# Reordering of the last two Strassen products, and of the sums and activations that follow them, in the gated feed-forward loop

A Trainium2 kernel in raw Bass, reviewed for correctness before it was run.

## The reference

~~~python
import numpy as np
import jax
import jax.numpy as jnp
def _softmax(x, axis=-1):
    return jax.nn.softmax(x, axis=axis)
def _gelu(x):
    return jax.nn.gelu(x, approximate=True)
def _silu(x):
    return jax.nn.silu(x)
def _sigmoid(x):
    return jax.nn.sigmoid(x)
def _layernorm(x, axis=-1, eps=1e-05):
    m = jnp.mean(x, axis=axis, keepdims=True)
    v = jnp.var(x, axis=axis, keepdims=True)
    return (x - m) / jnp.sqrt(v + eps)
def _scatter_add(tgt, idx, src, axis=0):
    return tgt.at[idx].add(src)
def _segment_sum(src, seg, n):
    return jax.ops.segment_sum(src, seg, n)
kernel_name = 'mk_flamingo_gated_d1_seqx_r4_7e32c1'
def setup_inputs(seed: int=0):
    np.random.seed(seed)
    _w = jnp.asarray
    def _rec_inputs():
        import jax
        import jax.numpy as jnp
        _rk = jax.random.key(seed)
        x = -0.0005207 + 1.001 * jax.random.normal(jax.random.fold_in(_rk, 1), (8, 256, 512), jnp.float32)
        _lenS = 256 - jax.random.randint(jax.random.fold_in(_rk, 7), (8,), 0, max(1, 256 // 4) + 1, jnp.int32)
        _lenS2 = 256 - jax.random.randint(jax.random.fold_in(_rk, 8), (8,), 0, max(1, 256 // 4) + 1, jnp.int32)
        _ctx_2048P = jax.random.normal(jax.random.fold_in(_rk, 12), (8, 16, 512), jnp.float32)
        _ctx_2048c = jax.random.dirichlet(jax.random.fold_in(_rk, 512), 0.3 * jnp.ones((16,), jnp.float32), (8, 256))
        _ctx_2048t = jnp.einsum('bsk,bkd->bsd', _ctx_2048c, _ctx_2048P)
        _ctx_2048t = _ctx_2048t * jax.lax.rsqrt(jnp.mean(jnp.square(_ctx_2048t)) + 1e-12) * 0.953939
        ctx_2048 = -5.72187e-05 + 0.999849 * (_ctx_2048t + 0.3 * jax.random.normal(jax.random.fold_in(_rk, 612), (8, 256, 512), jnp.float32))
        _validS = jnp.arange(256)[None, :] < _lenS[:, None]
        _validS2 = jnp.arange(256)[None, :] < _lenS2[:, None]
        _causal = jnp.tril(jnp.ones((256, 256), dtype=bool))
        mask_BxSx4224_bf0 = jnp.logical_not(jnp.ones((8, 256, 1056), dtype=bool))
        _g = jax.random.normal(jax.random.fold_in(_rk, 9001), (2, 1), jnp.float32)
        _g = jnp.sign(_g) * jnp.maximum(jnp.abs(_g), 1.0) + (_g == 0) * 1.0
        g_xattn = _g[0]
        g_ffn = _g[1]
        return (x, ctx_2048, mask_BxSx4224_bf0, g_xattn, g_ffn)
    x, ctx_2048, mask_BxSx4224_bf0, g_xattn, g_ffn = _rec_inputs()
    def _L0_xattn_setup():
        import jax, jax.numpy as jnp
        import numpy as np
        import math
        DIM = 512
        B, Q_LEN, KV_LEN = (8, 128, 1024)
        key = jax.random.key(seed)
        ks = jax.random.split(key, 8)
        x = jax.random.normal(ks[0], (B, Q_LEN, DIM), dtype=jnp.float32)
        mask = jnp.zeros((B, Q_LEN, KV_LEN + Q_LEN), dtype=bool)
        k_cache = jax.random.normal(ks[1], (B, KV_LEN, DIM), dtype=jnp.float32)
        v_cache = jax.random.normal(ks[2], (B, KV_LEN, DIM), dtype=jnp.float32)
        scale = 1.0 / math.sqrt(DIM)
        wq = jax.random.normal(ks[3], (DIM, DIM), dtype=jnp.float32) * scale
        wk = jax.random.normal(ks[4], (DIM, DIM), dtype=jnp.float32) * scale
        wv = jax.random.normal(ks[5], (DIM, DIM), dtype=jnp.float32) * scale
        wo = jax.random.normal(ks[6], (DIM, DIM), dtype=jnp.float32) * scale
        return {'x': x, 'mask': mask, 'k_cache': k_cache, 'v_cache': v_cache, 'wq': wq, 'wk': wk, 'wv': wv, 'wo': wo}
    _L0_xattn_all = _L0_xattn_setup()
    _L0_xattn_in = {k: v for k, v in _L0_xattn_all.items() if k in ('wq', 'wk', 'wv', 'wo')}
    del _L0_xattn_all
    def _L0_ffn_setup():
        import jax, jax.numpy as jnp
        import numpy as np
        TOP_K = 8
        NEG_INF = -1000000000.0
        key = jax.random.key(seed)
        ks = jax.random.split(key, 6)
        B, S, H, I, E, G, GS = (1, 512, 512, 352, 64, 8, 8)
        sc = 0.02
        return {'hidden_states': jax.random.normal(ks[0], (B, S, H), jnp.float32), 'gate_w': jax.random.normal(ks[1], (E, H), jnp.float32) * sc, 'mask_up_w': jax.random.normal(ks[2], (G, H, GS), jnp.float32) * sc, 'gate_proj_w': jax.random.normal(ks[3], (G, I, H), jnp.float32) * sc, 'up_proj_w': jax.random.normal(ks[4], (G, I, H), jnp.float32) * sc, 'down_proj_w': jax.random.normal(ks[5], (G, H, I), jnp.float32) * sc, 'inv_map': jnp.arange(G * GS, dtype=jnp.int64).reshape(G, GS)}
    _L0_ffn_all = _L0_ffn_setup()
    _L0_ffn_in = {k: v for k, v in _L0_ffn_all.items() if k in ('gate_w', 'mask_up_w', 'gate_proj_w', 'up_proj_w', 'down_proj_w', 'inv_map')}
    del _L0_ffn_all
    return {'x': x, 'ctx_2048': ctx_2048, 'mask_BxSx4224_bf0': mask_BxSx4224_bf0, 'g_xattn': g_xattn, 'g_ffn': g_ffn, 'L0_xattn_wq': _L0_xattn_in['wq'], 'L0_xattn_wk': _L0_xattn_in['wk'], 'L0_xattn_wv': _L0_xattn_in['wv'], 'L0_xattn_wo': _L0_xattn_in['wo'], 'L0_ffn_gate_w': _L0_ffn_in['gate_w'], 'L0_ffn_mask_up_w': _L0_ffn_in['mask_up_w'], 'L0_ffn_gate_proj_w': _L0_ffn_in['gate_proj_w'], 'L0_ffn_up_proj_w': _L0_ffn_in['up_proj_w'], 'L0_ffn_down_proj_w': _L0_ffn_in['down_proj_w'], 'L0_ffn_inv_map': _L0_ffn_in['inv_map']}
def reference(x, ctx_2048, mask_BxSx4224_bf0, g_xattn, g_ffn, L0_xattn_wq, L0_xattn_wk, L0_xattn_wv, L0_xattn_wo, L0_ffn_gate_w, L0_ffn_mask_up_w, L0_ffn_gate_proj_w, L0_ffn_up_proj_w, L0_ffn_down_proj_w, L0_ffn_inv_map):
    import jax
    import jax.numpy as jnp
    def _L0_xattn_ref(x, mask, k_cache, v_cache, wq, wk, wv, wo):
        import jax, jax.numpy as jnp
        import numpy as np
        import math
        DIM = 512
        B, Q_LEN, KV_LEN = (8, 128, 1024)
        q = jnp.einsum('bsd,ed->bse', x, wq)
        k_new = jnp.einsum('bsd,ed->bse', x, wk)
        v_new = jnp.einsum('bsd,ed->bse', x, wv)
        k = jnp.concatenate([k_cache, k_new], axis=1)
        v = jnp.concatenate([v_cache, v_new], axis=1)
        scale = 1.0 / math.sqrt(q.shape[-1])
        scores = jnp.einsum('bqd,bkd->bqk', q, k) * scale
        attn = jax.nn.softmax(scores, axis=-1)
        out = jnp.einsum('bqk,bkd->bqd', attn, v)
        return jnp.einsum('bqd,ed->bqe', out, wo)
    def _L0_ffn_ref(hidden_states, gate_w, mask_up_w, gate_proj_w, up_proj_w, down_proj_w, inv_map):
        import jax, jax.numpy as jnp
        import numpy as np
        TOP_K = 8
        NEG_INF = -1000000000.0
        B, S, H = hidden_states.shape
        x = hidden_states.reshape(-1, H)
        N = x.shape[0]
        E = gate_w.shape[0]
        scores = jax.nn.softmax(x @ gate_w.T, axis=-1)
        topk_w, topk_idx = jax.lax.top_k(scores, TOP_K)
        w_e = jnp.zeros((N, E), x.dtype).at[jnp.arange(N)[:, None], topk_idx].add(topk_w)
        flat = w_e[:, inv_map]
        scalar = flat.sum(-1)
        soft = jax.nn.softmax(jnp.where(flat == 0, NEG_INF, flat), axis=-1)
        xg = x[:, None, :] + jnp.einsum('ngi,ghi->ngh', soft, mask_up_w)
        g = jnp.einsum('ngh,gih->ngi', xg, gate_proj_w)
        u = jnp.einsum('ngh,gih->ngi', xg, up_proj_w)
        a = jax.nn.silu(g) * u
        d = jnp.einsum('ngi,ghi->ngh', a, down_proj_w)
        y = jnp.einsum('ng,ngh->nh', scalar, d)
        return y.reshape(B, S, H)
    x = x + jnp.tanh(g_xattn[0]) * _L0_xattn_ref(_layernorm(x, axis=-1), mask_BxSx4224_bf0, ctx_2048, ctx_2048, L0_xattn_wq, L0_xattn_wk, L0_xattn_wv, L0_xattn_wo)
    x = x + jnp.tanh(g_ffn[0]) * _L0_ffn_ref(_layernorm(x, axis=-1), L0_ffn_gate_w, L0_ffn_mask_up_w, L0_ffn_gate_proj_w, L0_ffn_up_proj_w, L0_ffn_down_proj_w, L0_ffn_inv_map)
    return x
_drawn_inputs = setup_inputs
def setup_inputs(seed=0):
    import zlib
    import numpy as np
    out = dict(_drawn_inputs(seed))
    spreads = {}
    factors = {'L0_ffn_gate_w': 8.0,
     'L0_ffn_mask_up_w': 8.0,
     'L0_ffn_gate_proj_w': 7.238,
     'L0_ffn_up_proj_w': 7.29,
     'L0_ffn_down_proj_w': 7.099}
    for name, (base, spread) in spreads.items():
        noise = np.random.default_rng([zlib.crc32(name.encode()), seed]).standard_normal(out[name].shape)
        drawn = base * np.exp(spread * noise) if base else spread * noise
        out[name] = jnp.asarray(drawn.astype(out[name].dtype))
    for name, factor in factors.items():
        out[name] = (out[name] * factor).astype(out[name].dtype)
    return out
~~~

## The kernel before

This version passed the check below.

Parts that the change does not touch are left out, as marked.

~~~python
from contextlib import ExitStack
import concourse.bass as bass
from concourse import mybir
ALU = mybir.AluOpType
ACT = mybir.ActivationFunctionType
AX = mybir.AxisListType
F32 = mybir.dt.float32
F32R = mybir.dt.float32r
I32 = mybir.dt.int32
P = 128
B, S, D = 8, 256, 512
DT = D // P
ST = S // P
NT = B * ST
N = B * S
KEYS = 2 * S
KT = KEYS // P
BANK = 512
E, G, GS, INNER = 64, 8, 8, 352
HALF_E = E // 2
HALF_G = G // 2
PAIRS = G * INNER // P // 2
PASSES = 2
TOKENS = N // PASSES
UNITS = PASSES * PAIRS
QUADS = 2 * UNITS
UNIT_TILES = TOKENS // P
WARM_UP = 36
SLICE = P // HALF_G
STACK = 4 * HALF_E
A_HI, A_LO, A_REST, A_HI_2 = (slice(i * HALF_E, (i + 1) * HALF_E) for i in range(4))
W_G0, W_S2, W_U0, W_S1, W_G1, W_S3, W_U1, W_S4 = range(8)
GROUP_A, GROUP_B, GROUP_C = slice(0, 3), slice(3, 6), slice(6, 8)
GROUP_A_LATER = slice(0, 2)
T1, T4, T3, T2, X00, X10, X11 = range(7)
GATE, UP, DIFF = range(3)
SUM_1, SUM_2, SUM_3, ACTED = range(4)
SCALE = float(D) ** -0.5
EPS = 1e-5
NEG_INF = -1e9
RSQRT_SEED = float(0x5F3759DF)
REFINE = 2
CUBIC = 0.375 ** 0.5
NORM_STEPS = 4 + 4 * REFINE
ROUTE_STEPS = (1, 5, 6)
ORDER = (X00, T2, X10, T1, T3, T4, X11)
HOMES = (0, 3, 1, 4, 2, 5, 6)
ROUTED_ON_ODD = (4, 5, 6, 8, 9, 10, 13, 18)
PIECE = P
PIECES = 4
def f32(ap):
    return ap.bitcast(F32)
def early_tiles(q):
    return 0 if q <= 2 or q == QUADS - 1 else 2
def soon_sum(q):
    return q in (12, 13)
def late_sum(q):
    return 2 <= q < QUADS - 1 and q + 1 not in ROUTED_ON_ODD and not soon_sum(q)
def split_products(hi_l, lo_l, hi_r, lo_r, tiles):
    return [pair for k in tiles for pair in
            ((lo_l(k), hi_r(k)), (hi_l(k), lo_r(k)), (hi_l(k), hi_r(k)))]
def accumulate(nc, out, pairs):
    for n, (stationary, moving) in enumerate(pairs):
        last = nc.tensor.matmul(out, stationary, moving, start=n == 0, stop=n == len(pairs) - 1)
    return last
class Steps:
    def __init__(self, engine, semaphore, per_turn):
        self.engine, self.semaphore, self.per_turn = engine, semaphore, per_turn
    def begin(self, turn):
        self.before, self.n = turn * self.per_turn, 0
    def __call__(self, instruction):
        self.n += 1
        instruction.then_inc(self.semaphore, 1)
        self.engine.wait_ge(self.semaphore, self.before + self.n)
    def end(self):
        assert self.n == self.per_turn
class Parts:
    def __init__(self, b=None):
        self.first = b == 0
        self.second = b == 1
        self.next = b is None or b + 1 < B
        self.back = b is None or b >= 1
        self.route = b is None or b >= 2
        self.stack = b is None or b >= 3
class Quad:
    def __init__(self, q):
        self.q = q
        self.u, self.j = divmod(q, 2)
        self.s, self.p = divmod(self.u, PAIRS)
        self.set = q % 2
        self.begins_pass = self.p == 0 and self.j == 0
        self.first_pass = self.s == 0
def layer_program(nc, x, ctx_nat, ctx_t, w_qkvo, w_gate_up, w_down, mask_up, gate_t, inv_map, gains, out):
    with ExitStack() as stack:
        def sem(name):
            return stack.enter_context(nc.semaphore(name))
# ... lines 97 to 253 left out
        BANKS = ((2, 3, 0), (1, 4, 5))
        bank = [stack.enter_context(nc.psum_tensor(f"bank{i}", [P, BANK], F32)) for i in range(8)]
        x2h_dram = nc.dram_tensor("x2h", (P, DT, N), F32, kind="Internal").ap()
        x2l_dram = nc.dram_tensor("x2l", (P, DT, N), F32, kind="Internal").ap()
        x2_dram = nc.dram_tensor("x2", (P, DT, N), F32, kind="Internal").ap()
        th_dram = nc.dram_tensor("token_sums_h", (P, 4, 2, N // 2), F32, kind="Internal").ap()
        tl_dram = nc.dram_tensor("token_sums_l", (P, 4, 2, N // 2), F32, kind="Internal").ap()
        soft_dram = nc.dram_tensor("soft_stacks", (STACK, 2, N), F32, kind="Internal").ap()
        scal_dram = nc.dram_tensor("scals", (NT, 2 * HALF_G, P), F32, kind="Internal").ap()
        a_dram = nc.dram_tensor("a_stacks", (2 * PAIRS, STACK, 3 * P), F32, kind="Internal").ap()
# ... lines 264 to 304 left out
        s_p5 = sem("product5_read")
        s_m1, s_m6, s_m2, s_m5, s_c11, s_m7, s_m4, s_m3 = map(
            sem, ("m1_ready", "m6_ready", "m2_ready", "m5_ready", "c11_ready", "m7_ready", "m4_ready", "m3_ready"))
        s_s1, s_s2, s_s3, s_c22, s_c21, s_c12 = map(
            sem, ("sum1_done", "sum2_done", "sum3_done", "c22_done", "c21_done", "c12_done"))
        s_silu_0, s_silu_1, s_prod, s_act = map(sem, ("silu0_done", "silu1_done", "prod_done", "act_ready"))
        s_at_hi, s_at_lo = sem("at_hi_done"), sem("at_lo_done")
        s_down, s_res = sem("down_ready"), sem("residual_done")
# ... lines 313 to 328 left out
        def _(sp):
# ... lines 330 to 424 left out
                sp.dma_start(f32(soft_t[:, j]).rearrange("p c n -> p (c n)"),
                             soft_dram[:, j, s * TOKENS:(s + 1) * TOKENS]).then_inc(s_soft_in[j], 16)
            def load_scalars(s, j):
                for g in range(HALF_G):
                    row = scal_dram[s * UNIT_TILES:(s + 1) * UNIT_TILES, HALF_G * j + g].unsqueeze(0)
                    sp.dma_start(scalars[g * SLICE:(g + 1) * SLICE, j].rearrange("p c (t n) -> p (c t) n", n=P),
                                 row.broadcast_to([SLICE, UNIT_TILES, P])).then_inc(s_scal_in[j], 16)
            sp.wait_ge(s_kc_lo, B)
            sp.wait_ge(s_vc_lo, B)
            load_weights(quads[1])
            store_soft(B - 4)
            sp.wait_ge(s_v, NT)
            for order in range(4, 7):
                load_block(0, order)
            sp.wait_ge(s_scores, NT)
            load_weights(quads[2])
            sp.wait_ge(s_o, NT)
            sp.wait_ge(s_soft_out, 16 * (B - 3))
            for j in range(2):
                load_soft(0, j)
            sp.wait_ge(s_y, NT)
            sp.wait_ge(s_scal_out, 16 * (B - 3))
            for j in range(2):
                load_scalars(0, j)
            for quad in quads:
                q, u, j = quad.q, quad.u, quad.j
                if q == 2:
                    store_x2(B - 1, x2r_hi, x2r_lo)
                if 1 <= q < QUADS - 2:
                    sp.wait_ge(s_fw_lo, 3 * q + 3)
                    load_weights(quads[q + 2])
                if q + 1 < QUADS and not quads[q + 1].first_pass:
                    after = quads[q + 1]
                    sp.wait_ge(s_m3, q)
                    sp.dma_start(f32(a_stack[:, after.j]).rearrange("p m r -> p (m r)"),
                                 a_dram[2 * after.p + after.j]).then_inc(s_a_in[after.j], 16)
                if j == 1:
                    if u == 0:
                        sp.wait_ge(s_o, NT)
                    else:
                        sp.wait_ge(s_wd_lo, 2 * u)
                    sp.dma_start(wd_raw[:], w_down[quad.p]).then_inc(s_wd_in, 16)
                if q == 0:
                    store_x2(B - 2, x2r_hi, x2r_lo)
                if q == 5:
                    store_scalars(B - 3)
                if q == 8:
                    store_soft(B - 3)
                if q == 9:
                    store_scalars(B - 2)
                if q == 14:
                    store_soft(B - 2)
                    store_scalars(B - 1)
                if q == 19:
                    store_soft(B - 1)
                if q == 21:
                    for order, read in enumerate((s_m1, s_m6)):
                        sp.wait_ge(read, q + 1)
                        load_block(1, order + 1)
                if quad.first_pass:
                    sp.wait_ge(s_a_st, q + 1)
                    sp.dma_start(a_dram[q], f32(a_stack[:, j]).rearrange("p m r -> p (m r)")).then_inc(s_a_out[j], 16)
                if q in (11, 13, 15, 17):
                    if q == 11:
                        sp.wait_ge(s_flat, B)
                    load_piece(PIECES + (q - 11) // 2)
                if q in (12, 14, 16, 18):
                    store_piece(PIECES + (q - 12) // 2)
                if q == 20:
# ... lines 494 to 498 left out
                if q == 21:
                    sp.wait_ge(s_m3, q)
                    load_soft(1, 0)
                    for order, read in enumerate((s_m2, s_p5, s_m7, s_m4)):
                        sp.wait_ge(read, q + 1)
                        load_block(1, order + 3)
# ... lines 505 to 524 left out
        def _(pool):
# ... lines 526 to 548 left out
            def weight_sums(quad):
                raw = raw_of(quad)
                pool.wait_ge(s_w_in[quad.q % 2], 16 * (quad.q // 2 + 1))
                nc.gpsimd.tensor_tensor(raw[:, W_S1], raw[:, W_U0], raw[:, W_U1], ALU.add).then_inc(s_sums, 1)
                nc.gpsimd.tensor_tensor(raw[:, W_S3], raw[:, W_G0], raw[:, W_U0], ALU.subtract).then_inc(s_sums, 1)
                pool.wait_ge(s_sums, 4 * quad.q + 1)
# ... lines 555 to 640 left out
        def _(eng):
# ... lines 642 to 656 left out
            def out_hi(b, stored=None):
                if stored is not None:
                    eng.wait_ge(s_x2_out, 32 * stored)
                for j in range(2):
# ... lines 661 to 700 left out
            def iteration(b, part):
# ... lines 702 to 717 left out
                key_hi(1)
                if not part.first:
                    context_keys_hi(b)
                if part.stack:
# ... lines 722 to 731 left out
                if part.stack:
                    soft_t_copy(b - 3)
                if not part.first:
                    context_values_hi(b)
                if part.route:
                    token_exp(r)
                for t in range(ST):
                    hi_of(s_v, s_v_hi, 2 * b + t + 1, v_hi[:, ST + t, :], bank[6 + t][:])
                if not part.next:
                    for n, group in enumerate((GROUP_A, GROUP_B, GROUP_C)):
                        weight_high(quads[0], n, group)
# ... lines 743 to 753 left out
                if part.route:
                    weights_copy(r)
                if part.next and not part.first:
                    norm_hi(b + 1)
                if b in (5, 6):
# ... lines 759 to 770 left out
            for b in range(B):
                iteration(b, Parts(b))
                if b == 1:
                    eng.wait_ge(s_mu, 16)
                    for copied in (A_HI, A_LO, A_HI_2):
                        nc.scalar.copy(mu[:, :, :, copied], mu_raw[:]).then_inc(s_mu_hi, 1)
            def act_high(quad, c):
                q, u, j = quad.q, quad.u, quad.j
                hi, _ = at_block(u, j, c)
# ... lines 780 to 800 left out
            def exponentials(tokens=None, groups=None):
                nc.scalar.preload_act_table(ACT.Exp)
                if tokens is not None:
                    token_exp(tokens)
                if groups is not None:
                    soft_exp(groups)
                nc.scalar.preload_act_table(ACT.Silu)
            nc.scalar.preload_act_table(ACT.Silu)
            def first_sum(quad):
                q = quad.q
# ... lines 811 to 814 left out
            for quad in quads:
                q, u, s = quad.q, quad.u, quad.s
                sums = tmp[quad.set]
                psum_a = bank[BANKS[quad.set][0]]
                after = quads[q + 1] if q + 1 < QUADS else None
# ... lines 820 to 823 left out
                if q >= 3:
                    act_high(quads[q - 1], 1)
                if q == 2:
                    logits_copy(B - 1)
# ... lines 828 to 852 left out
                if q == 16:
                    eng.wait_ge(s_soft_out, 16 * (B - 1))
                    soft_copies(B - 1)
                if q == 18:
                    soft_t_copy(B - 1)
                if q in (12, 14, 16, 18):
                    piece_high(PIECES + (q - 12) // 2)
                if after:
                    eng.wait_ge(s_m2, q + 1)
                    if q == 1:
                        eng.wait_ge(s_a, q + 1)
                    weight_high(after, 0, group_a(after))
                if q == 0:
                    late_x2_hi(B - 2, 4)
                    x2_whole(B - 2, 4)
                    eng.wait_ge(s_m7, q + 1)
                    weight_high(after, 1, GROUP_B)
                eng.wait_ge(s_c11, q + 1)
                if q >= 2:
                    eng.wait_ge(s_at_lo, 2 * q - 3)
                nc.scalar.activation(sums[:, ACTED], psum_a[:], ACT.Silu).then_inc(s_silu_0, 1)
                if q == 2:
                    act_high(quads[1], 1)
                if after and q >= 1:
                    eng.wait_ge(s_m7, q + 1)
                    weight_high(after, 1, GROUP_B)
                if q == 0:
                    first_sum(after)
                if q == 1:
                    eng.wait_ge(s_x2_out, 32 * (B - 1))
                    late_x2_hi(B - 1, 6)
                    act_high(quads[0], 1)
                    eng.wait_ge(s_x2_raw_out, 16 * (B - 1))
                    x2_whole(B - 1, 6)
                if q == QUADS - 1:
                    down_weights(UNITS - 1)
                if after:
                    eng.wait_ge(s_m3, q + 1)
                    weight_high(after, 2, GROUP_C)
                if quad.j == 1:
                    act_high(quad, 0)
                eng.wait_ge(s_c12, q + 1)
                nc.scalar.activation(sums[:, SUM_2], sums[:, SUM_2], ACT.Silu).then_inc(s_silu_1, 1)
                if quad.j == 0:
                    act_high(quad, 0)
            act_high(quads[-1], 1)
        @block.vector
        def _(dve):
            norm_steps = [0]
            def apart():
                nc.vector.tensor_copy(scrap[:], ident[:, 0:1])
            def step(ins):
                norm_steps[0] += 1
                ins.then_inc(s_norm, 1)
                dve.wait_ge(s_norm, norm_steps[0])
            def rsqrt_of_variance(step, variance, y, width):
                v, z, bits = var_eps[:, 0:width], newton[:, 0:width], seed[:, 0:width]
                w = bits.bitcast(F32)
                step(nc.vector.tensor_scalar(v, variance, EPS, None, ALU.add))
                step(nc.vector.tensor_scalar(bits, v.bitcast(I32), 1, None, ALU.logical_shift_right))
                step(nc.vector.tensor_scalar(y.bitcast(I32), bits, -1.0, RSQRT_SEED, ALU.mult, ALU.add))
                for _ in range(REFINE):
                    step(nc.vector.tensor_tensor(z, y, y, ALU.mult))
                    step(nc.vector.scalar_tensor_tensor(out=z, in0=z, scalar=CUBIC, in1=v, op0=ALU.mult, op1=ALU.mult))
                    step(nc.vector.scalar_tensor_tensor(out=w, in0=z, scalar=1.25 / CUBIC, in1=z, op0=ALU.subtract, op1=ALU.mult))
                    step(nc.vector.scalar_tensor_tensor(out=y, in0=w, scalar=1.875, in1=y, op0=ALU.add, op1=ALU.mult))
            def norm_stats(t0, t1):
                for t in range(t0, t1):
                    if t < ST:
                        dve.wait_ge(s_x0[t], 16)
                    last = nc.vector.bn_stats(stats_x[:, t, :], xres[:, t, :])
                step(last)
                for t in range(t0, t1):
                    last = nc.vector.bn_aggr(mv[:, t, :], stats_x[:, t, :])
                step(last)
                rsqrt_of_variance(step, mv[:, t0:t1, 1], rstd[:, t0:t1], t1 - t0)
            def norm_apply(b):
                for t in range(ST):
                    n = ST * b + t
# ... lines 932 to 946 left out
            def residual(b, t, first=4):
# ... lines 948 to 950 left out
                nc.vector.scalar_tensor_tensor(out=row, in0=bank[first + t][:], scalar=out_coef[:, t:t + 1], in1=row,
                                               op0=ALU.mult, op1=ALU.add).then_inc(s_x1, 1)
                dve.wait_ge(s_x1, n + 1)
                apart()
# ... lines 955 to 980 left out
            def route_top(r):
                route = route_step[1]
                route.begin(r)
                dve.wait_ge(s_exp_tok, r + 1)
                route(nc.vector.tensor_reduce(tok_sum[:], prob[:], AX.X, ALU.add))
                route(nc.vector.reciprocal(tok_inv[:], tok_sum[:]))
                route(nc.vector.tensor_tensor(prob[:], prob[:], per_row(tok_inv[:], E), ALU.mult))
# ... lines 988 to 1001 left out
            def route_groups(r):
# ... lines 1003 to 1005 left out
                route(nc.vector.tensor_scalar(soft, flat, 0.0, NEG_INF, ALU.is_equal, ALU.mult))
                route(nc.vector.tensor_tensor(soft, soft, flat, ALU.add))
                route(nc.vector.tensor_reduce(grp_max[:], soft_group, AX.X, ALU.max))
                nc.vector.tensor_tensor(soft_group, soft_group, per_row(grp_max[:], GS),
                                        ALU.subtract).then_inc(s_gcentre, 1)
            def route_scalars(r):
                by_group = flat.rearrange("p t (g s) -> p (t g) s", s=GS)
                scal_flat = scal[:].rearrange("p t h g -> p (t h g)")
                route = route_step[2]
                route(nc.vector.tensor_reduce(scal_flat, by_group, AX.X, ALU.add))
                nc.vector.tensor_scalar(scal_out[:].rearrange("p t h g -> p (t h g)"), scal_flat,
                                        gain[:, 1:2], None, ALU.mult).then_inc(s_scal, 1)
            def route_shares(r):
                route = route_step[2]
                dve.wait_ge(s_exp_grp, r + 1)
                route(nc.vector.tensor_reduce(grp_sum[:], soft_group, AX.X, ALU.add))
                route(nc.vector.reciprocal(grp_inv[:], grp_sum[:]))
                route.end()
# ... lines 1024 to 1051 left out
            def iteration(b, part):
# ... lines 1053 to 1070 left out
                if part.stack:
# ... lines 1072 to 1074 left out
                    route_stack(b - 3)
                if part.next and not part.first:
                    norm_apply(b + 1)
                if part.back:
# ... lines 1079 to 1099 left out
                if b in (5, 6):
                    piece_sums(2 * (b - 5) + 1)
                if part.next and not part.first:
                    norm_lo(b + 1)
                if part.stack:
# ... lines 1105 to 1122 left out
            def constants():
# ... lines 1124 to 1130 left out
                step(nc.vector.tensor_scalar(inv_neg[:], inv_f[:], 0.0, float(E), ALU.is_lt, ALU.mult))
                step(nc.vector.tensor_tensor(inv_f[:], inv_f[:], inv_neg[:], ALU.add))
                step(nc.vector.tensor_copy(expert_f[:], expert_i[:]))
                step(nc.vector.tensor_scalar(pick[:], inv_f[:], expert_f[:, 0:1], None, ALU.is_equal))
                step(nc.vector.tensor_tensor(fold[:], ident[:, 0:E], ident[:, E:2 * E], ALU.add))
            dve.wait_ge(s_ident, 1)
            norm_stats(0, ST)
            norm_apply(0)
            weight_lo(0, 0)
            norm_lo(0)
            weight_lo(0, 1)
            for m in range(1, 3):
                for j in range(2):
                    weight_lo(m, j)
            dve.wait_ge(s_gain, 1)
            for b in range(B):
                iteration(b, Parts(b))
            def late_x2_lo(r, first):
                for j in range(2):
                    at = slice(2 * j, 2 * j + 2)
                    lo_of(s_x2_hi, s_x2_lo, 2 * r + j + 1, x2r_lo[:, at, :], bank[first + j][:], x2r_hi[:, at, :])
            def a_tile(quad):
                q, j = quad.q, quad.j
                scratch = a_tmp[quad.set]
                columns = group_mask[:].unsqueeze(1).broadcast_to([STACK, 2, P])
                dve.wait_ge(s_a, q + 1)
                if q == 2:
                    dve.wait_ge(s_at_lo, 2)
                nc.vector.tensor_tensor(scratch[:, 0:2], bank[BANKS[quad.set][2]][:, 0:2 * P].rearrange("p (m r) -> p m r", m=2),
                                        columns, ALU.mult).then_inc(s_a_masked, 1)
                dve.wait_ge(s_a_masked, q + 1)
                nc.vector.tensor_tensor(scratch[:, DIFF], scratch[:, GATE], scratch[:, UP],
                                        ALU.subtract).then_inc(s_a_diff, 1)
                if q >= 2:
                    dve.wait_ge(s_m3, q - 1)
                    dve.wait_ge(s_a_out[j], 16 * quad.p)
                dve.wait_ge(s_a_diff, q + 1)
                nc.vector.tensor_copy(a_stack[:, j], scratch[:]).then_inc(s_a_hi, 1)
                dve.wait_ge(s_a_hi, q + 1)
                nc.vector.tensor_tensor(a_stack[A_LO, j], scratch[A_LO], f32(a_stack[A_LO, j]),
                                        ALU.subtract).then_inc(s_a_st, 1)
            def scaled(quad, c, part):
                q = quad.q
                dve.wait_ge(s_prod, 2 * q + c + 1)
                if quad.p == 0:
                    dve.wait_ge(s_scal_in[quad.j], 16 * HALF_G * (quad.s + 1))
                nc.vector.tensor_tensor(part, part, scalars[:, quad.j, c], ALU.mult).then_inc(s_act, 1)
            def add_down(n):
                u, t = divmod(n, UNIT_TILES)
                row = xres[:, u // PAIRS * UNIT_TILES + t, :]
                dve.wait_ge(s_down, n + 1)
                nc.vector.tensor_tensor(row, row, bank[6 + t % 2][:], ALU.add).then_inc(s_res, 1)
            def piece_low(i):
                dve.wait_ge(s_piece_hi, i + 1)
                nc.vector.tensor_tensor(sums_lo[piece_home(i)][:], sums_raw[piece_home(i)][:], f32(sums_hi[piece_home(i)][:]),
                                        ALU.subtract).then_inc(s_piece_lo, 1)
            def second_sum(quad):
                q = quad.q
                sums = tmp[quad.set]
                dve.wait_ge(s_s1, q + 1)
                dve.wait_ge(s_m6, q + 1)
                nc.vector.tensor_tensor(sums[:, SUM_2], sums[:, SUM_1], bank[BANKS[quad.set][1]][:],
                                        ALU.add).then_inc(s_s2, 1)
            def second_activations(quad):
                sums = tmp[quad.set]
                dve.wait_ge(s_silu_1, quad.q + 1)
                dve.wait_ge(s_c22, quad.q + 1)
                nc.vector.tensor_tensor(sums[:, SUM_3], sums[:, SUM_3], sums[:, SUM_2], ALU.mult).then_inc(s_prod, 1)
                scaled(quad, 1, sums[:, SUM_3])
            for quad in quads:
                q = quad.q
                sums = tmp[quad.set]
                psum_b, psum_c = bank[BANKS[quad.set][1]], bank[BANKS[quad.set][2]]
                below = 4 * (q - 2)
                early = early_tiles(q)
                if q not in (1, 2):
                    second_sum(quad)
                    if q == 0:
# ... lines 1209 to 1225 left out
                if q >= 2:
                    dve.wait_ge(s_at_lo, 2 * q - 2)
                nc.vector.tensor_tensor(sums[:, SUM_3], sums[:, SUM_1], psum_b[:], ALU.add).then_inc(s_s3, 1)
                if q == 0:
                    dve.wait_ge(s_coef, B)
# ... lines 1231 to 1233 left out
                dve.wait_ge(s_m5, q + 1)
                nc.vector.tensor_tensor(sums[:, SUM_3], sums[:, SUM_3], psum_c[:], ALU.add).then_inc(s_c22, 1)
                if q == 0:
                    dve.wait_ge(s_x2, NT - 2)
# ... lines 1238 to 1244 left out
                for n in range(early):
                    add_down(below + n)
                if q == 3:
                    route_top(B - 2)
                if q == 4:
                    dve.wait_ge(s_scal_out, 16 * (B - 3))
                    route_groups(B - 3)
                if q == 5:
                    route_scalars(B - 3)
                    route_shares(B - 3)
                if q == 6:
                    route_stack(B - 3)
                if q == 7:
                    route_top(B - 1)
                if q == 8:
                    dve.wait_ge(s_scal_out, 16 * (B - 2))
                    route_groups(B - 2)
                if q == 9:
                    route_scalars(B - 2)
                if q == 10:
                    route_shares(B - 2)
                if q == 12:
                    route_stack(B - 2)
                if q == 13:
                    dve.wait_ge(s_scal_out, 16 * (B - 1))
                    route_groups(B - 1)
                if q == 14:
                    route_scalars(B - 1)
                if q == 15:
                    route_shares(B - 1)
                if q == 17:
                    route_stack(B - 1)
                if q in (12, 14, 16, 18):
                    piece_low(PIECES + (q - 12) // 2)
                dve.wait_ge(s_m4, q + 1)
                nc.vector.tensor_tensor(sums[:, SUM_1], sums[:, SUM_1], psum_b[:], ALU.add).then_inc(s_c21, 1)
                if q == 0:
                    second_sum(quads[1])
                dve.wait_ge(s_c21, q + 1)
                dve.wait_ge(s_silu_0, q + 1)
                nc.vector.tensor_tensor(sums[:, ACTED], sums[:, ACTED], sums[:, SUM_1], ALU.mult).then_inc(s_prod, 1)
                if q == 2:
                    add_down(below)
                scaled(quad, 0, sums[:, ACTED])
                if q == 2:
                    add_down(below + 1)
                dve.wait_ge(s_m3, q + 1)
                nc.vector.tensor_tensor(sums[:, SUM_2], sums[:, SUM_2], psum_c[:], ALU.add).then_inc(s_c12, 1)
                if q == 0:
                    a_tile(quads[1])
                if q >= 2:
                    for n in range(2 if q == 2 else early, 3):
                        add_down(below + n)
                if q >= 2 and soon_sum(q):
                    add_down(below + 3)
                if q == 1:
                    second_sum(quads[2])
                    a_tile(quads[2])
                elif q >= 2:
                    second_activations(quad)
                if q >= 2 and not late_sum(q) and not soon_sum(q):
                    add_down(below + 3)
            for n in range(UNIT_TILES * (UNITS - 1), UNIT_TILES * UNITS - 1):
                add_down(n)
            for half in range(2):
                columns = slice(half * 2 * P, (half + 1) * 2 * P)
                dve.wait_ge(s_down, UNIT_TILES * UNITS + half)
                nc.vector.tensor_tensor(xres[:, NT - 1, columns], xres[:, NT - 1, columns], bank[half][:, 0:2 * P],
                                        ALU.add).then_inc(s_res, 1)
        @block.tensor
        def _(pe):
            def mm(out_ap, pairs):
                return accumulate(nc, out_ap, pairs)
            def project_t(m, b0, ready, j, lands=None):
                for e in (2 * j, 2 * j + 1):
                    arriving = lands is not None and e == 2 * j
                    w_e = [w[:, :, e * P:(e + 1) * P] for w in (w_hi(m), w_lo(m))]
                    pairs = split_products(lambda k: w_e[0][:, k], lambda k: w_e[1][:, k],
                                           lambda k: xnt_hi[:, k, :], lambda k: xnt_lo[:, k, :], range(DT))
                    if arriving:
                        pairs = [(w[:, k], xnt_hi[:, k, :]) for k in range(DT) for w in w_e]
                        pairs += [(w_e[0][:, k], xnt_lo[:, k, :]) for k in range(DT)]
# ... lines 1327 to 1405 left out
            def iteration(b, part):
                r = b - 2
                if not part.first:
                    pe.wait_ge(s_exp, 2 * b)
                for j in range(2):
# ... lines 1411 to 1413 left out
                if part.first:
                    pe.wait_ge(s_w_lo, 4)
                if not part.second:
                    project_t(1, 2, s_k, 0)
                if part.route:
# ... lines 1419 to 1540 left out
            def masked_products(quad):
                q, psum_c = quad.q, banks_of(quad)[2]
                if q >= 2:
                    pe.wait_ge(s_c12, q - 1)
                if quad.first_pass:
                    pe.wait_ge(s_fw_lo, 3 * q + 3)
                    if q == 0:
                        pe.wait_ge(s_mu_lo, 1)
                    a_products(quad, psum_c)
            def product_2(quad):
                q, psum_a = quad.q, banks_of(quad)[0]
# ... lines 1552 to 1554 left out
            def product_5(quad):
                q, psum_c = quad.q, banks_of(quad)[2]
                if quad.first_pass:
                    pe.wait_ge(s_a_masked, q + 1)
                product(psum_c, W_S1, quad, 3, True).then_inc(s_p5, 1)
            def product_7(quad):
                q, psum_b = quad.q, banks_of(quad)[1]
                pe.wait_ge(s_s2, q + 1)
                product(psum_b, W_S3, quad, 4, False).then_inc(s_m7, 1)
            def soft_products(quad):
                q, s, j = quad.q, quad.s, quad.j
                psum_a, _, psum_c = banks_of(quad)
                if s == 0:
                    pe.wait_ge(s_a_st, q + 1)
                else:
                    pe.wait_ge(s_a_in[j], 16 * (quad.p + 1))
                if quad.p == 0:
                    pe.wait_ge(s_soft_in[j], 16 * (s + 1))
                soft_product(psum_c, quad, UP, 1).then_inc(s_m5, 1)
                soft_product(psum_a, quad, GATE, 0).then_inc(s_c11, 1)
            def product_4(quad):
# ... lines 1576 to 1578 left out
                product(psum_b, W_U1, quad, 5, False)
                soft_product(psum_b, quad, UP, 0).then_inc(s_m4, 1)
            def product_3(quad):
                q, psum_c = quad.q, banks_of(quad)[2]
                pe.wait_ge(s_c22, q + 1)
                product(psum_c, W_S4, quad, 6, False)
                soft_product(psum_c, quad, DIFF, 1).then_inc(s_m3, 1)
            quad, after = quads[0], quads[1]
            product_1(quad)
# ... lines 1588 to 1601 left out
            product_6(after)
            product_3(quad)
            pe.wait_ge(s_x1, NT)
            logits(B - 2, *late_tokens())
# ... lines 1606 to 1613 left out
            product_4(after)
            product_3(after)
            for quad in quads[2:]:
                q = quad.q
# ... lines 1618 to 1629 left out
                    pe.wait_ge(s_logit_sb, B)
                    logit_folds(7)
                if q == 5:
                    pe.wait_ge(s_we, B - 1)
                    weight_transposes(7)
                if q == 6:
                    pe.wait_ge(s_wet_sb, B - 1)
                    flat_products()
                if q == 8:
                    stack_transposes(B - 3)
                if q == 9:
                    pe.wait_ge(s_we, B)
                    weight_transposes(7)
                if q == 10:
                    pe.wait_ge(s_wet_sb, B)
                    flat_products()
                if q == 13:
                    stack_transposes(B - 2)
                if q == 18:
                    stack_transposes(B - 1)
                product_2(quad)
                product_5(quad)
                product_7(quad)
                soft_products(quad)
                for n in range(early):
                    if n == 1 and q == 4:
                        pe.wait_ge(s_centre, B)
                    if n == 1 and q in (5, 9):
                        pe.wait_ge(s_wet_sb, B - 1 if q == 5 else B)
                    if n == 1 and q in (6, 10):
                        pe.wait_ge(s_flat_sb, B - 1 if q == 6 else B)
                    if n == 1 and q in (8, 13, 18):
                        pe.wait_ge(s_st_sb, {8: B - 2, 13: B - 1, 18: B}[q])
                    down(below + n)
                product_4(quad)
                product_3(quad)
                for n in range(early, 4):
                    if q == 2 and n == 0:
                        pe.wait_ge(s_logit_sb, B)
                    if q == 2 and n == 1:
                        pe.wait_ge(s_centre, B - 1)
                    down(below + n)
            for n in range(UNIT_TILES * (UNITS - 1), UNIT_TILES * UNITS - 1):
                down(n)
            at = slice(3 * P, 4 * P)
            blocks = [at_block(UNITS - 1, j, 1) for j in range(2)]
            hi, lo = wd_of(UNITS - 1)
            pe.wait_ge(s_silu_0, QUADS)
            pe.wait_ge(s_c21, QUADS)
            for half in range(2):
                columns = slice(half * 2 * P, (half + 1) * 2 * P)
                mm(bank[half][:, 0:2 * P], split_products(lambda k: blocks[k][0][:, at], lambda k: blocks[k][1][:, at],
                                                          lambda k: hi[:, k, columns], lambda k: lo[:, k, columns],
                                                          range(2))).then_inc(s_down, 1)
def kernel(**inputs):
    import numpy as np
    import concourse.bacc as bacc
    from concourse.bass_utils import run_bass_kernel_spmd
    given = {name: np.asarray(value) for name, value in inputs.items()}
    def by_k_tile(w):
        return w.T.reshape(DT, P, w.shape[0]).transpose(1, 0, 2)
    w_qkvo = np.stack([by_k_tile(given[f"L0_xattn_w{n}"]) for n in "qkvo"])
    ctx = given["ctx_2048"]
    ctx_t = ctx.transpose(0, 2, 1).reshape(B, DT, P, S).transpose(0, 2, 1, 3)
    def inner_rows(w):
        return w.reshape(2, HALF_G, PAIRS, SLICE, D).transpose(2, 0, 1, 3, 4).reshape(PAIRS, 2, P, D)
    gate_up = np.stack([inner_rows(given[f"L0_ffn_{n}_proj_w"]) for n in ("gate", "up")], axis=2)
    gate_up = gate_up.reshape(PAIRS, 2, 2, P, 2, 2, P).transpose(0, 1, 6, 4, 2, 5, 3).reshape(PAIRS, 2, P, 4, 2 * P)
    down = inner_rows(given["L0_ffn_down_proj_w"].transpose(0, 2, 1)).transpose(0, 2, 1, 3)
    mask_up = given["L0_ffn_mask_up_w"].transpose(1, 0, 2).reshape(DT, P, 2, HALF_E).transpose(1, 0, 2, 3)
# ... lines 1700 to 1713 left out
    args = [nc.dram_tensor(name, value.shape, mybir.dt.from_np(value.dtype), kind="ExternalInput").ap()
            for name, value in arrays.items()]
    out = nc.dram_tensor("out", (B, S, D), F32, kind="ExternalOutput").ap()
# ... lines 1717 to 1720 left out
~~~

## The change

From quad 3 on, the tensor engine runs `product_3` before `product_4`. The C12 sum and its Silu can then start while the other product still runs, and the chain that ends in `second_activations` gets shorter. The vector engine takes `last_sum` ahead of the C21 sum, and the scalar engine runs `second_silu` before it splits the next quad's last weight group. Places that used `s_m3` as proof that both products had finished now also wait for `s_m4`.

~~~diff
--- before.py
+++ after.py
@@ -53,8 +53,10 @@
 def early_tiles(q):
     return 0 if q <= 2 or q == QUADS - 1 else 2
 def soon_sum(q):
     return q in (12, 13)
+def third_first(q):
+    return q >= 3
 def late_sum(q):
     return 2 <= q < QUADS - 1 and q + 1 not in ROUTED_ON_ODD and not soon_sum(q)
 def split_products(hi_l, lo_l, hi_r, lo_r, tiles):
     return [pair for k in tiles for pair in
@@ -455,8 +457,9 @@
                     load_weights(quads[q + 2])
                 if q + 1 < QUADS and not quads[q + 1].first_pass:
                     after = quads[q + 1]
                     sp.wait_ge(s_m3, q)
+                    sp.wait_ge(s_m4, q)
                     sp.dma_start(f32(a_stack[:, after.j]).rearrange("p m r -> p (m r)"),
                                  a_dram[2 * after.p + after.j]).then_inc(s_a_in[after.j], 16)
                 if j == 1:
                     if u == 0:
@@ -883,19 +886,27 @@
                     late_x2_hi(B - 1, 6)
                     act_high(quads[0], 1)
                     eng.wait_ge(s_x2_raw_out, 16 * (B - 1))
                     x2_whole(B - 1, 6)
+                def second_silu():
+                    eng.wait_ge(s_c12, q + 1)
+                    nc.scalar.activation(sums[:, SUM_2], sums[:, SUM_2], ACT.Silu).then_inc(s_silu_1, 1)
                 if q == QUADS - 1:
                     down_weights(UNITS - 1)
+                if third_first(q):
+                    second_silu()
                 if after:
                     eng.wait_ge(s_m3, q + 1)
+                    eng.wait_ge(s_m4, q + 1)
                     weight_high(after, 2, GROUP_C)
-                if quad.j == 1:
+                if third_first(q):
                     act_high(quad, 0)
-                eng.wait_ge(s_c12, q + 1)
-                nc.scalar.activation(sums[:, SUM_2], sums[:, SUM_2], ACT.Silu).then_inc(s_silu_1, 1)
-                if quad.j == 0:
-                    act_high(quad, 0)
+                else:
+                    if quad.j == 1:
+                        act_high(quad, 0)
+                    second_silu()
+                    if quad.j == 0:
+                        act_high(quad, 0)
             act_high(quads[-1], 1)
         @block.vector
         def _(dve):
             norm_steps = [0]
@@ -1162,8 +1173,9 @@
                 nc.vector.tensor_tensor(scratch[:, DIFF], scratch[:, GATE], scratch[:, UP],
                                         ALU.subtract).then_inc(s_a_diff, 1)
                 if q >= 2:
                     dve.wait_ge(s_m3, q - 1)
+                    dve.wait_ge(s_m4, q - 1)
                     dve.wait_ge(s_a_out[j], 16 * quad.p)
                 dve.wait_ge(s_a_diff, q + 1)
                 nc.vector.tensor_copy(a_stack[:, j], scratch[:]).then_inc(s_a_hi, 1)
                 dve.wait_ge(s_a_hi, q + 1)
@@ -1275,8 +1287,13 @@
                 if q == 17:
                     route_stack(B - 1)
                 if q in (12, 14, 16, 18):
                     piece_low(PIECES + (q - 12) // 2)
+                def last_sum():
+                    dve.wait_ge(s_m3, q + 1)
+                    nc.vector.tensor_tensor(sums[:, SUM_2], sums[:, SUM_2], psum_c[:], ALU.add).then_inc(s_c12, 1)
+                if third_first(q):
+                    last_sum()
                 dve.wait_ge(s_m4, q + 1)
                 nc.vector.tensor_tensor(sums[:, SUM_1], sums[:, SUM_1], psum_b[:], ALU.add).then_inc(s_c21, 1)
                 if q == 0:
                     second_sum(quads[1])
@@ -1287,10 +1304,10 @@
                     add_down(below)
                 scaled(quad, 0, sums[:, ACTED])
                 if q == 2:
                     add_down(below + 1)
-                dve.wait_ge(s_m3, q + 1)
-                nc.vector.tensor_tensor(sums[:, SUM_2], sums[:, SUM_2], psum_c[:], ALU.add).then_inc(s_c12, 1)
+                if not third_first(q):
+                    last_sum()
                 if q == 0:
                     a_tile(quads[1])
                 if q >= 2:
                     for n in range(2 if q == 2 else early, 3):
@@ -1660,10 +1677,13 @@
                         pe.wait_ge(s_flat_sb, B - 1 if q == 6 else B)
                     if n == 1 and q in (8, 13, 18):
                         pe.wait_ge(s_st_sb, {8: B - 2, 13: B - 1, 18: B}[q])
                     down(below + n)
+                if third_first(q):
+                    product_3(quad)
                 product_4(quad)
-                product_3(quad)
+                if not third_first(q):
+                    product_3(quad)
                 for n in range(early, 4):
                     if q == 2 and n == 0:
                         pe.wait_ge(s_logit_sb, B)
                     if q == 2 and n == 1:
~~~

## The check

The check is the build for the chip, then a run in the instruction-level simulator with its race detector on. The run must end, and the outputs must be finite and agree with the reference within bounds. The ways it can end:

A. it passes
B. a data race: two accesses to the same memory (SBUF, PSUM or DRAM) that nothing orders, a PSUM bank conflict among them
C. a semaphore race: a wait that different increments can meet, or an increment or clear that is not ordered with a wait and can change what the wait sees
D. deadlock or hang: instructions wait on each other for ever, whether the build finds the cycle, the simulator stops, or the run times out
E. NaN or inf turns up in an output or on the way
F. wrong values: finite, but they differ from the reference by more than the check allows
G. a read of memory that was never written or still holds another tile's data, or an access out of bounds
H. the build refuses the kernel: no space, an operand or instruction that the hardware rules do not allow, or a check of the builder such as low-precision accumulation
I. the chip stops the program with an error

## The review, before the run

**Size of the loop.** PAIRS = 11, UNITS = 22 and QUADS = 44. Quads 0–21 are the first pass and quads 22–43 the second. `third_first` holds from quad 3.

**PSUM.**
- `product_3` adds into `psum_c` and waits `s_c22 >= q+1`, so the vector read of `psum_c` is finished. Safe.
- `last_sum` reads `psum_c` after `s_m3`. The next writer of that set waits `s_c12 >= q-1` in `masked_products`. Safe.
- `product_4` writes `psum_b` while `last_sum` reads `psum_c`. BANKS puts these in different banks.
- Reuse of `psum_b` by `product_6` must rest on `s_c21`. `s_c12` no longer implies it. That definition is not shown, but the per-bank pattern suggests the right wait.
- The tail waits `s_c21 >= 44`. In vector order that still follows the C12 sums of quads 42 and 43, so bank 0 is free.

**Places where m3 stood for m4.**
- `a_tile` and the `a_stack` load gained an `s_m4` wait with matching counts (`q-1` and `q`).
- `weight_high(after, 2, GROUP_C)` waits both at `q+1`, so U1 and S4 are not overwritten early.
- `load_soft(1, 0)` at q == 21 waits only `s_m3 >= 21` by name. Quad 22 is second pass, so the `a_stack` branch above has already waited `s_m4 >= 21` on the same queue. Safe.
- Block order 6 is loaded after `s_m4 >= 22`, the reader of the home it takes. Safe.

**Sums.**
- SUM_2 is written by `second_sum`. `product_7` waits `s_s2`, and m3 follows m7 on the tensor engine, so the read in `last_sum` is ordered.
- `second_silu` waits `s_c12`, and `second_activations` waits `s_silu_1`.
- The order of increments on `s_prod`, `s_act` and `s_at_hi` is unchanged: c = 0, then c = 1.

**Deadlock.** `second_silu(q)` needs C12, which needs m3, C22 and the early `down` tiles. Those tiles need activations no later than `act_high(q-1, 0)`, issued one iteration earlier. m3(q) does not need `weight_high(after, 2)`. No cycle found.

**Weights of group C, the doubtful place.** `product_3` reads the high and low parts of W_S4, and `product_4` reads W_U1. Both belong to GROUP_C, whose low parts are complete at `s_fw_lo >= 3q+3`.

The body of `product_3` has one explicit wait, `pe.wait_ge(s_c22, q + 1)`. In the first pass `masked_products` waits `s_fw_lo` at `3 * q + 3` before any of this, so quads 3–21 are covered. In the second pass that branch is skipped.

The group C wait must then be inside `product` or in `product_4`. Three lines at the head of `product_4` are not shown. The unpacking and the `s_s3` wait fill two, which leaves room for one wait. `product_2`, first of group B, likewise has room for one wait beyond `s_s1`. `product_5`, `product_7` and `product_3` have none. This fits a wait placed only at the first product of each group. With the order swapped, `product_3` would come before it.

Other orderings do not close the gap:
- - `s_a_in` for quad q, up to quad 42, is issued after `s_fw_lo >= 3q`, which is the previous quad's weights.
- The chain through `s_s1` and `s_c22` passes the scalar engine after `weight_high`, so it proves the high part only.
- On even quads the early `down` needs the low part of activation (q-1, 0). That probably follows group C's low part on its engine.
- On odd quads, 23 onwards, the early `down` and the vector wait `s_at_lo >= 2q-2` need only activation (q-2, 1). Its high part is issued before quad q's group C.
- At quad 43 there is no early `down` at all.

So from quad 23 at the latest, the read of W_S4's low part probably has nothing ordering it after its write. The data would usually have landed in time, so a detector is likelier to object than the values. This wait deserves the least trust.

**Shapes, dtypes, numerics.** Operands are unchanged. C12 and C21 read and write separate sums, so the results do not depend on their order.

Chances: A 0.26, B 0.60, C 0.02, D 0.04, E 0.01, F 0.03, G 0.02, H 0.01, I 0.01.

Forecast: B

## The result

The version failed with a data race.

~~~text
RaceCondition: Single-core race (core 0)
READ(wgu_lo_119) without proper synchronization with prior op WRITE(wgu_lo_119) which is Pool instruction #344, but this READ is only synchronized with Pool instructions through #339.
Prior Instruction I-1256 :  PL TensorTensor wait:S[wgu_hi_done]>=72 out=[dt.float32r@wgu_lo_119_set+1536:[[2048, 128], [1, 512]]] in=[dt.float32@wgu_raw0_144_set+1536:[[2048, 128], [1, 512]], dt.float32@wgu_hi_118_set+1536:[[2048, 128], [1, 512]]] op=AluOpType.subtract  update:S[wgu_lo_done]++1
Current Instruction I-10674 :  PE Matmult wait:S[c22_done]>=24 out=[dt.float32@bank5_set:[[512, 128], [1, 512]]] in=[dt.float32r@x2t_139_set+10240:[[14336, 128], [1, 512]], dt.float32r@wgu_lo_119_set+1792:[[2048, 128], [1, 128]]] start_tensor_calc=False stop_tensor_calc=False tile_size=(128, 128) tile_position=(0, 0) 
~~~

## The repair

A later version passed the same check. Against the failing version:

~~~diff
--- before.py
+++ after.py
@@ -1591,18 +1591,19 @@
                 soft_product(psum_a, quad, GATE, 0).then_inc(s_c11, 1)
             def product_4(quad):
                 q, psum_b = quad.q, banks_of(quad)[1]
                 pe.wait_ge(s_fw_lo, 3 * q + 3)
                 pe.wait_ge(s_s3, q + 1)
                 product(psum_b, W_U1, quad, 5, False)
                 soft_product(psum_b, quad, UP, 0).then_inc(s_m4, 1)
             def product_3(quad):
                 q, psum_c = quad.q, banks_of(quad)[2]
+                pe.wait_ge(s_fw_lo, 3 * q + 3)
                 pe.wait_ge(s_c22, q + 1)
                 product(psum_c, W_S4, quad, 6, False)
                 soft_product(psum_c, quad, DIFF, 1).then_inc(s_m3, 1)
             quad, after = quads[0], quads[1]
             product_1(quad)
             product_6(quad)
             attend(B - 1)
             masked_products(quad)
             product_2(quad)
~~~

## Why

**The fault.** From quad 3 on, the change makes the tensor engine issue `product_3(quad)` ahead of `product_4(quad)`. Both read weights from `GROUP_C = slice(6, 8)`: `product_4` reads `W_U1` (6) and `product_3` reads `W_S4` (7).

The repair's context shows that the wait for this group's low part, `pe.wait_ge(s_fw_lo, 3 * q + 3)`, stood at the head of `product_4`. `product_3` had one explicit wait, `pe.wait_ge(s_c22, q + 1)`. In the old order it inherited the other from `product_4`, which ran earlier on the same engine. The swap put the reader before the wait.

**Why the first pass is covered.** `masked_products` waits `s_fw_lo` at `3 * q + 3` under `if quad.first_pass:`. Quads 0 to 21 are first pass, and `third_first` takes quads 3 to 21 of these. From quad 22 that branch is not taken.

**The numbers in the message.**
- The reading matmul waits `c22_done` >= 24. With the threshold `q + 1`, that is quad 23, in the second pass.
- Its output is `bank5_set`. Quad 23 is odd, and `BANKS[1]` is `(1, 4, 5)`, whose third entry is `psum_c`.
- Its operand starts at `wgu_lo` offset 1792. A row has 2048 elements in eight slots of 256, so 1792 = 7 × 256 is `W_S4`.
- The Pool write starts at 1536 = 6 × 256 and covers 512 elements, which are slots 6 and 7, group C.
- The write waits `wgu_hi_done` >= 72. At three groups a quad, 3 × 23 + 3 = 72 is the third group of quad 23.
- `split_products` begins with `(lo_l(k), hi_r(k))`, so if `product`, which is not printed, uses it, a product's first matmul reads the low weights. The reported matmul carries the `c22_done` wait and reads `wgu_lo`, which fits the first one.

The tensor engine was known to be ordered only after Pool instruction #339, and the write is #344. The `s_c22` chain therefore did not prove that Pool had finished group C's low part.

**The repair.** Its one added line puts `pe.wait_ge(s_fw_lo, 3 * q + 3)` at the head of `product_3`. At quad 23 the threshold is 72. The reported write increments `wgu_lo_done` when it completes. If that is the name of `s_fw_lo`, whose creation is not printed, and Pool adds one for each group in order, this write is the 72nd increment and the matmul cannot start before it. This is a cure: it orders the read after the write and does not hide it from the check. The later version passed.

From quad 3 on, the equal wait left in `product_4` repeats what `product_3` has already waited for. It is harmless. For quad 2, where `product_4` still runs first, it remains the earlier of the two.

The other lines of the change have no part in the fault. These are the added `s_m4` waits, `last_sum`, and the moved `second_silu`. The passing version keeps them all.

**Not settled.** The check reported quad 23 and not quad 22, which also skips the first-pass wait. That fits quad 22's early `down` tiles reading activations of `(quad 21, c 0)`, whose high part is issued after quad 22's group C. Quad 23's early tiles read c 1 of quads 20 and 21, whose high parts are issued before quad 23's group C. The code that makes the activations' low parts is not printed, so this is inference. Later quads with the same exposure were not run to a report. What Pool #339 computes cannot be counted from the printed code.

## On a chip

It could do harm: the Trainium skill's page "Trainium Architecture — The Big Picture" says that engines run independently and that unsynchronised access to the same memory is a real hazard, so the matmul could take whatever the `wgu_lo` slot held before. By the message the low part is raw minus high, so a stale one would give finite wrong sums. Whether the timing on a chip would ever let the read overtake the write is not shown.

## The review in hindsight

The review was right, in both the letter and the place. The deciding step was to ask which wait protects each product's weights and not only its sums: "This fits a wait placed only at the first product of each group. With the order swapped, `product_3` would come before it."

It inferred the wait at the head of `product_4` from the printed bodies and from the room in the three lines left out. The repair's context confirms that wait exactly.

It then tested other orderings with numbers and separated even from odd quads by their early `down` tiles. That led to "from quad 23 at the latest", and the message's `c22_done` >= 24 is quad 23. It also saw that `masked_products` covers only the first pass.

No real flaw shows. The 0.26 left for a pass reflects a wait that could only be inferred.

## What to carry to other kernels

When two steps on one engine change places, list every wait that the later step inherited from the earlier one, for its inputs as well as its outputs. Here the change added the product-done waits with care, but the wait for the shared weight group stayed with the step that used to run first. Check each phase of a loop separately: a wait under a condition such as `first_pass` can cover half of the trips and leave the rest bare. A semaphore chain through other engines proves nothing about a writer that none of its waits covers.
